# A change to a kernel

A Trainium2 kernel in raw Bass. Each change is traced through the code before it is run; then its result is given, and at the end why.

## The inputs

From the reference program:

~~~python
kernel_name = 'mk_xattn_ffn_d1_seqx_r4_0ca18f'
~~~

The reference program's inputs, by name, type and shape:

~~~text
x: float32 [16, 128, 1024]
ctx_4096: float32 [16, 128, 1024]
L0_xattn_Wq: float32 [512, 128]
L0_xattn_Wk: float32 [512, 128]
L0_xattn_Wv: float32 [512, 128]
L0_xattn_Wo: float32 [128, 512]
L0_xattn_bo: float32 [128]
L0_xattn_g: float32 [1, 128, 1]
L0_ffn_Wq: float32 [64, 1024]
L0_ffn_Wr: float32 [48, 64]
L0_ffn_aux_keys: float32 [256, 64]
L0_ffn_aux_values: float32 [256, 1024]
L0_ffn_Wvd: float32 [64, 1024]
L0_ffn_Wvu: float32 [1024, 64]
L0_ffn_Wu1: float32 [256, 1024]
L0_ffn_bu1: float32 [256]
L0_ffn_Wu2: float32 [1, 256]
L0_ffn_bu2: float32 [1]
L0_ffn_gate_w1: float32 []
L0_ffn_gate_bias: float32 []
L0_ffn_log_rel: float32 [256]
~~~

## The kernel

This version passes the check below. Parts that the changes do not touch are left out, as marked.

~~~python
import concourse.bass as bass
from concourse import mybir
from contextlib import ExitStack
F32 = mybir.dt.float32
F32R = mybir.dt.float32r
ALU = mybir.AluOpType
ACT = mybir.ActivationFunctionType
AX = mybir.AxisListType.X
P = 128
B = 16
C = 128
N = 1024
H, DH = 8, 64
HD = H * DH
T = HD // P
J = N // P
HALF = N // 2
PAIR = 2 * H
EARLY = 8
YB = 4
BY_VECTOR = 4
BLK = 32
QUAD = P // BLK
MOVED = 16 * QUAD * QUAD
LN_EPS = 1e-5
NORM_FLOOR = 1e-24
BOT, RDIM, NSLOT, TOPK, VB = 64, 48, 256, 8, 64
UH = N // 4
UQ = UH + BOT
NEG = -3.0e38
TAU_LOW, TAU_HIGH, EARLY_EXIT = 0.5, 2.0, 0.05
def wait(engine, sem, value):
    if value > 0:
        engine.wait_ge(sem, value)
def place(h):
    return (h % 2) * (H // 2) + h // 2
def attention_ffn_kernel(nc, x, ctx_rows, ctx_cols, WqT_raw, WkT_raw, Wv_rows, WoT_rows, bo_row, g_col, Wuq_cols,
# ... lines 38 to 40 left out
    with ctx:
        def sb(name, shape, dt=F32, scope=ctx):
            return scope.enter_context(nc.sbuf_tensor(name, shape, dt))
        def sem(name):
            return ctx.enter_context(nc.semaphore(name))
        X = sb("x_all", [P, B, N])
# ... lines 47 to 50 left out
        rstd2 = sb("rstd2", [P, B, 1])
        nb2 = sb("nb2", [P, B, 1])
        VV = sb("VV", [P, NSLOT // P, P])
        scoreB = sb("scoreB", [P, 2 * NSLOT])
        q_hd = sb("q_hd", [P, T, N])
        qs_sb = sb("qs_sb", [P, 2, N])
        mt_sb = sb("mt_sb", [P, 2, T, C])
# ... lines 58 to 92 left out
        U = sb("U", [P, H, C], scope=att)
# ... lines 94 to 105 left out
        ffn = ExitStack()
        Wuq_in = sb("Wuq_in", [P, J, UQ], scope=ffn)
        WuqT = [sb(f"WuqT{s}", [P, J, UQ], F32R, ffn) for s in ("_hi", "_lo")]
        q_rows = sb("q_rows", [P, B, P], scope=ffn)
        hbuf = sb("hbuf", [P, 2, N], scope=ffn)
        bu1 = sb("bu1", [P, UH], scope=ffn)
        hT = [sb(f"hT{s}", [P, 2, J, C], F32R, ffn) for s in ("_hi", "_lo")]
        Wu2 = sb("Wu2", [P, UH], scope=ffn)
        units = sb("units", [P, 2, UH], scope=ffn)
        query = sb("query", [P, B, C], scope=ffn)
        WvuT_in = sb("WvuT_in", [P, N], scope=ffn)
        WvuT_hi = sb("WvuT_hi", [P, N], F32R, ffn)
        WvuT_lo = sb("WvuT_lo", [P, N], F32R, ffn)
# ... lines 119 to 128 left out
        learned = sb("learned", [P, B, 1], scope=ffn)
        top8 = sb("top8", [P, 2, TOPK], scope=ffn)
        replaced = sb("replaced", [P, NSLOT], scope=ffn)
        outside = sb("outside", [P, NSLOT], scope=ffn)
        logits = sb("logits", [P, 2, NSLOT], scope=ffn)
        nlmax = sb("nlmax", [P, 2], scope=ffn)
        w_sb = sb("w_sb", [P, 2, NSLOT], scope=ffn)
# ... lines 136 to 144 left out
        y_out = q_hd
        def ps(name, shape):
            return ctx.enter_context(nc.psum_tensor(name, shape, F32))
# ... lines 148 to 153 left out
        def k_psum(b, i):
            return q_slot if b == 0 and i % 2 else k_slot
        def unit_psum(b):
            return gm if b < EARLY else turn[:, b % 2 * HALF:(b % 2 + 1) * HALF]
        def early_step(b, i):
            return 4 * (b - B - 1) + i
        small = [gm[:, :], ob[:, :]]
        w_psum = turn[:, 0:NSLOT]
        z_psum = turn[:, HALF:HALF + C]
        def score_psum(b):
            return k_slot[:, b * HALF:(b + 1) * HALF] if b < 2 else small[b % 2]
        def query_psum(b):
            return q_slot[:, b % 2 * HALF:b % 2 * HALF + P] if b >= B - 2 else small[b % 2][:, 0:P]
        def queries(b):
            if b == B:
                return range(B - 2, B)
            return range(2 * (b - EARLY - 1), 2 * (b - EARLY))
        def last_parts(b):
            return [slice(0, HALF), slice(HALF, N)] if b == B - 1 else [slice(0, N)]
        logtotal_psum = gm[:, HALF - 1:HALF]
        k_weights_in = sem("k_weights_in")
# ... lines 175 to 179 left out
        log_rel_in = sem("log_rel_in")
# ... lines 181 to 186 left out
        out_stored = [sem(f"out_stored{k}") for k in range(YB)]
# ... lines 188 to 198 left out
        score_ready = sem("score_ready")
# ... lines 200 to 255 left out
        y_done = sem("y_done")
        h_T = sem("h_T")
        hT_hi_done = sem("hT_hi_done")
        hT_lo_done = sem("hT_lo_done")
        units_prod = sem("units_prod")
        units_biased = sem("units_biased")
        rows_copied = sem("rows_copied")
        rows_T = sem("rows_T")
        query_done = sem("query_done")
        gelu_done = sem("gelu_done")
        gelu_weighted = sem("gelu_weighted")
        learned_done = sem("learned_done")
        gate_tanh = sem("gate_tanh")
# ... lines 269 to 271 left out
        scores = sem("scores")
        top_step = sem("top_step")
        masked = sem("masked")
        outside_done = sem("outside_done")
        logits_ready = sem("logits_ready")
        w_done = sem("w_done")
        w_T = sem("w_T")
# ... lines 279 to 285 left out
        f_scaled = sem("f_scaled")
        wrec_done = sem("wrec_done")
        oscale_done = sem("oscale_done")
        y_ready = sem("y_ready")
        y_last = sem("y_last")
        block = ctx.enter_context(nc.Block())
        PERIODS = B + 3
        TABLES, FFN_DMAS = 5, 5
        def has(b):
            return 0 <= b < B
        @block.sync
        def _(sp):
            def load_ctx(b):
                wait(sp, ctx_hi_done, b)
                wait(sp, ctx_lo_done, b)
                sp.dma_start(ctx_in[:, :], ctx_rows[b]).then_inc(ctx_loaded, 16)
            def load_ctxT(b):
                wait(sp, g_prod, 2 * (b - 1))
                sp.dma_start(ctxT[:, b % 2, :, :], ctx_cols[b]).then_inc(ctxT_in[b % 2], 16)
            def load_x(b):
                sp.dma_start(X[:, b, :], x[b]).then_inc(x_in[b % 2], 16)
            def move_k(b, half):
                sp.wait_ge(k_T, 4 * b + 2 * half + 2)
                wait(sp, g_prod, 2 * (b - 1) + half + 1)
                for q in range(QUAD):
                    for a in range(QUAD):
                        sp.dma_start(ekT[q * BLK:(q + 1) * BLK, 2 * half:2 * half + 2, a, :],
                                     kt[a * BLK:(a + 1) * BLK, 2 * half:2 * half + 2,
                                        q * J * BLK:(q + 1) * J * BLK]).then_inc(k_moved[half], 16)
# ... lines 315 to 336 left out
            for half in range(2):
                sp.wait_ge(k_moved[half], MOVED * B)
            sp.dma_start(Wuq_in[:, :, :], Wuq_cols).then_inc(wuq_in, 16)
            sp.dma_start(bu1[:, :], bu1_row.broadcast_to([P, UH])).then_inc(ffn_in, 16)
            sp.wait_ge(q_prod, 4 * B)
            sp.wait_ge(g_prod, 2 * B)
            sp.wait_ge(m_prod, B)
            for src, dst in ((Wu2_row.broadcast_to([P, UH]), Wu2[:, :]),
                             (bu2_row.broadcast_to([P, 1]), bu2[:, :]),
                             (gate_w_row.broadcast_to([P, 1]), gate_w[:, :]),
                             (gate_b_row.broadcast_to([P, 1]), gate_b[:, :])):
                sp.dma_start(dst, src).then_inc(ffn_in, 16)
            sp.dma_start(WvuT_in[:, :], WvuT_raw).then_inc(wvu_in, 16)
            for b in range(B - BY_VECTOR):
                sp.wait_ge(y_ready, b + 1)
                sp.dma_start(out[b], y_out[:, b % YB, :]).then_inc(out_stored[b % YB], 16)
            parts = 0
            for b in range(B - BY_VECTOR, B):
                for cols in last_parts(b):
                    parts += 1
                    sp.wait_ge(y_last, parts)
                    sp.dma_start(out[b][:, cols], y_out[:, b % YB, cols]).then_inc(out_stored[b % YB], 16)
            for k in range(YB):
                sp.wait_ge(out_stored[k], 16 * (B // YB + (k == YB - 1)))
        @block.tensor
        def _(pe):
            def product(dst, lhs, rhs):
                nc.tensor.matmul(dst, lhs[0], rhs[0], start=True, stop=False)
                nc.tensor.matmul(dst, lhs[1], rhs[0], start=False, stop=False)
                return nc.tensor.matmul(dst, lhs[0], rhs[1], start=False, stop=True)
            def k_tile(b, i):
                pe.wait_ge(ctx_lo_done, b + 1)
                wait(pe, k_exp, 4 * b + i - (b == 0))
                for n in range(2):
                    cols = slice(n * HALF, (n + 1) * HALF)
                    last = product(k_psum(b, i)[:, cols], [w[:, i * P:(i + 1) * P] for w in WkT],
                                   [ctx_hi[:, b % 2, cols], ctx_lo[:, b % 2, cols]])
                last.then_inc(k_prod, 1)
# ... lines 375 to 402 left out
            def m_product(b):
                pe.wait_ge(g_copied, b + 1)
                for h in range(H):
                    r = DH * (h % 2)
                    last = nc.tensor.matmul(gm[r:r + DH, (h // 2) * C:(h // 2 + 1) * C],
                                            g_sb[:, h * DH:(h + 1) * DH], U[:, place(h), :], start=True, stop=True)
                last.then_inc(m_prod, 1)
# ... lines 410 to 423 left out
            def o_turn(b):
                pe.wait_ge(o_scaled, b + 1)
                for j in range(J):
                    last = nc.tensor.transpose(turn[:, j * P:(j + 1) * P], o_sb[:, b % 2, j, :], ident[:, :])
                last.then_inc(o_T, 1)
            def head_products():
                pe.wait_ge(head_weights_in, 16 * 2)
                for h in range(H):
                    r = DH * (h % 2)
                    last = nc.tensor.matmul(turn[:, place(h) * C:(place(h) + 1) * C], Wv_in[r:r + DH, h // 2, :],
                                            WoT_in[r:r + DH, h // 2, :], start=True, stop=True)
                last.then_inc(u_prod, 1)
# ... lines 436 to 443 left out
            def score_product():
                pe.wait_ge(vv_copied, 1)
                pe.wait_ge(rk_copied, 1)
                nc.tensor.matmul(ob[0:BOT, 0:NSLOT], Wr_in, rkT, start=True, stop=True).then_inc(b1_prod, 1)
# ... lines 448 to 455 left out
            def hidden_products(b, k):
                pe.wait_ge(hT_hi_done, b + 1)
                pe.wait_ge(hT_lo_done, b + 1)
                before = b if b < EARLY else b - 1
                wait(pe, units_biased, before)
                wait(pe, rows_copied, before)
                dst = unit_psum(b)
                for j in range(J):
                    for n, (a, c) in enumerate(((0, 0), (1, 0), (0, 1))):
                        last = nc.tensor.matmul(dst[:, 0:UQ], hT[a][:, k, j, :], WuqT[c][:, j, :],
                                                start=(j == 0 and n == 0), stop=(j == J - 1 and n == 2))
                last.then_inc(units_prod, 1)
            def query_transpose(b, k):
                pe.wait_ge(rows_copied, max(b, EARLY - 1) + 1)
                wait(pe, query_done, b - 1)
                nc.tensor.transpose(query_psum(b), q_rows[:, b, :], ident[:, :]).then_inc(rows_T, 1)
            def score(b):
                pe.wait_ge(query_done, b + 1)
                if b >= 4:
                    pe.wait_ge(masked, b - 1)
                nc.tensor.matmul(score_psum(b), query[:, b, :], scoreB[:, :], start=True, stop=True).then_inc(scores, 1)
            def hidden_step(b):
                if b == EARLY + 5:
                    pe.wait_ge(logsum_done, 1)
                    pe.wait_ge(query_done, 2 * (b - EARLY - 1))
                    nc.tensor.matmul(logtotal_psum, ones[:, :], logsum[:, :], start=True, stop=True).then_inc(logtotal, 1)
                if b + 1 < B:
                    if b == 0:
                        pe.wait_ge(q_sub, 4 * B)
                    h_transpose(b + 1, (b + 1) % 2)
                if b < B:
                    if b == 0:
                        pe.wait_ge(mt_copied, B)
                        pe.wait_ge(wuq_hi, 1)
                        pe.wait_ge(wuq_lo, 1)
                    if b == EARLY:
                        pe.wait_ge(x1_done, B)
                    if b < B - 1:
                        hidden_products(b, b % 2)
                if b > EARLY:
                    if b == EARLY + 1:
                        pe.wait_ge(units_biased, EARLY)
                        pe.wait_ge(o_copied, 2 * B)
                        pe.wait_ge(query_ones, 1)
                    if b == EARLY + 5:
                        pe.wait_ge(normv_step, 1)
                    for n in queries(b):
                        query_transpose(n, n % 2)
                if b == B - 2:
                    pe.wait_ge(log_rel_in, 16 * 2)
                    for n in range(2):
                        score(n)
                if b == B - 1:
                    hidden_products(b, b % 2)
                    pe.wait_ge(query_done, B - 2)
                    for n in range(2, 4):
                        score(n)
            copies = {q_turn: (q_copied, 4), o_turn: (x1_done, 1)}
            used = []
            def take_turn(user, b, i=0):
                if used:
                    before, n = used.pop()
                    pe.wait_ge(copies[before][0], n)
                used.append((user, copies[user][1] * b + i + 1))
# ... lines 520 to 567 left out
            def w_transpose(b, k):
                pe.wait_ge(w_done, b + 1)
                wait(pe, wT_copied, b)
                for s in range(NSLOT // P):
                    last = nc.tensor.transpose(w_psum[:, s * C:(s + 1) * C], w_sb[:, k, s * P:(s + 1) * P],
                                               ident[:, :])
                last.then_inc(w_T, 1)
            def z_product(b, k):
                pe.wait_ge(wT_copied, b + 1)
                wait(pe, z_split, b)
                for s in range(NSLOT // P):
                    last = nc.tensor.matmul(z_psum, VV[:, s, :], wT[:, k, s, :], start=(s == 0),
                                            stop=(s == NSLOT // P - 1))
                last.then_inc(z_prod, 1)
            def f_product(b, k):
                pe.wait_ge(z_split, b + 1)
                if b == 0:
                    pe.wait_ge(logits_ready, 2)
                if b - 2 < B - BY_VECTOR:
                    wait(pe, f_scaled, b - 1)
                else:
                    pe.wait_ge(y_last, b - 2 - (B - BY_VECTOR) + 1)
                for n in range(2):
                    cols = slice(n * HALF, (n + 1) * HALF)
                    nc.tensor.matmul(slot[k][:, cols], zT[:, k, :], WvuT_hi[:, cols], start=True, stop=False)
                    last = nc.tensor.matmul(slot[k][:, cols], zT[:, k, :], WvuT_lo[:, cols], start=False, stop=True)
                last.then_inc(f_prod, 1)
            pe.wait_ge(units_biased, B)
            pe.wait_ge(rows_copied, B)
            pe.wait_ge(query_done, B)
            pe.wait_ge(wvu_hi, 1)
            pe.wait_ge(wvu_lo, 1)
            for i in range(1, B + 3):
                if 4 <= i + 1 < B:
                    score(i + 1)
                if has(i - 2):
                    z_product(i - 2, i % 2)
                if has(i - 1):
                    w_transpose(i - 1, (i - 1) % 2)
                if has(i - 3):
                    f_product(i - 3, (i - 3) % 2)
        @block.scalar
        def _(act):
            def ctx_high(b):
                act.wait_ge(ctx_loaded, 16 * (b + 1))
                wait(act, k_prod, 4 * (b - 1))
                nc.scalar.copy(ctx_hi[:, b % 2, :], ctx_in[:, :]).then_inc(ctx_hi_done, 1)
            def x_layernorm(b):
                act.wait_ge(x_rstd, b + 1)
                act.wait_ge(x_nb, b + 1)
                wait(act, x_split, b)
                nc.scalar.activation(xn[:, :], X[:, b, :], ACT.Identity, bias=nb[:, :],
                                     scale=rstd[:, :]).then_inc(x_norm, 1)
            def x_high(b):
                act.wait_ge(x_norm, b + 1)
                wait(act, q_prod, 4 * (b - 1))
                nc.scalar.copy(xn_hi[:, b % 2, :], xn[:, :]).then_inc(x_hi, 1)
            def k_exponential(b, i):
                act.wait_ge(k_max, 4 * b + i + 1)
                wait(act, k_T, 4 * b + i - 1)
                wait(act, krec_done, b - 1)
                nc.scalar.activation(ek[:, i % 2, :], k_psum(b, i)[:, :], ACT.Exp, bias=nkm[:, i:i + 1],
                                     accum_out=ksum[:, b % 2, i:i + 1]).then_inc(k_exp, 1)
            def g_copy(b):
                act.wait_ge(g_prod, 2 * (b + 1))
                wait(act, m_prod, b)
                nc.scalar.copy(g_sb[:, :], gm[:, :]).then_inc(g_copied, 1)
            def q_exponential(b, i):
                act.wait_ge(q_sub, 4 * b + i + 1)
                nc.scalar.activation(qs_sb[:, i % 2, :], qs_sb[:, i % 2, :], ACT.Exp).then_inc(q_exp, 1)
            def q_copy(b, i):
                act.wait_ge(q_T, 4 * b + i + 1)
                wait(act, o_prod, 4 * (b - 1) + i + 1)
                nc.scalar.copy(q_hd[:, :, 2 * i * P:2 * (i + 1) * P],
                               turn[:, :].rearrange("p (t n) -> p t n", t=T)).then_inc(q_copied, 1)
            def o_copy(b, half):
                act.wait_ge(o_prod, 4 * b + 2 * (half + 1))
                wait(act, o_T, b - 1)
                wait(act, l2_sum, 2 * b)
                nc.scalar.copy(o_sb[:, b % 2, 4 * half:4 * half + 4, :],
                               ob[:, :].rearrange("p (j c) -> p j c", c=C)).then_inc(o_copied, 1)
# ... lines 649 to 656 left out
            def mt_scale(b):
                act.wait_ge(m_prod, b + 1)
                act.wait_ge(kscale_done, b + 1)
                wait(act, o_prod, 4 * (b - 1))
                for t in range(T):
                    last = nc.scalar.mul(mt_sb[:, b % 2, t, :], gm[:, t * C:(t + 1) * C], kscale[:, t:t + 1])
                last.then_inc(mt_copied, 1)
            def h_scale(b, k):
                act.wait_ge(nb2_done, b + 1)
                wait(act, h_T, b - 1)
                wait(act, y_done, b - 1)
                nc.scalar.activation(hbuf[:, k, :], X[:, b, :], ACT.Identity, bias=nb2[:, b, :],
                                     scale=rstd2[:, b, :]).then_inc(h_done, 1)
            def hT_high(b, k):
                act.wait_ge(h_T, b + 1)
                wait(act, units_prod, b - 1)
                nc.scalar.copy(hT[0][:, k, :, :], slot[k][:, :].rearrange("p (j c) -> p j c", j=J)).then_inc(hT_hi_done, 1)
            def unit_gelu(b, k):
                act.wait_ge(units_biased, b + 1)
                nc.scalar.activation(units[:, k, :], units[:, k, :], ACT.Gelu_apprx_tanh).then_inc(gelu_done, 1)
            def unit_sum(b, k):
                act.wait_ge(gelu_weighted, b + 1)
                nc.scalar.activation(units[:, k, :], units[:, k, :], ACT.Identity,
                                     accum_out=learned[:, b, :]).then_inc(learned_done, 1)
            def hidden_step(b):
                if b == 0:
                    act.wait_ge(q_prod, 4 * B)
                    act.wait_ge(m_prod, B)
                    hT_high(0, 0)
                if b + 1 < B:
                    hT_high(b + 1, (b + 1) % 2)
                if has(b - 1):
                    unit_gelu(b - 1, (b - 1) % 2)
                if b + 2 < B:
                    h_scale(b + 2, b % 2)
                if b == EARLY + 3:
                    act.wait_ge(varh_step, 2)
                    nc.scalar.activation(logv[:, :], varh[:, :], ACT.Ln, bias=ones[:, 0:1]).then_inc(logv_done, 1)
                if 0 < b < B:
                    unit_sum(b - 1, (b - 1) % 2)
# ... lines 697 to 767 left out
            def softmax_exp(b, k):
                act.wait_ge(logits_ready, b + 1)
                wait(act, w_T, b - 1)
                nc.scalar.activation(w_sb[:, k, :], logits[:, k, :], ACT.Exp, bias=nlmax[:, k:k + 1],
                                     accum_out=wsum[:, b, :]).then_inc(w_done, 1)
            def wT_copy(b, k):
                act.wait_ge(w_T, b + 1)
                wait(act, z_prod, b - 1)
                nc.scalar.copy(wT[:, k, :, :].rearrange("p s c -> p (s c)"), w_psum).then_inc(wT_copied, 1)
            def zT_copy(b, k):
                act.wait_ge(z_prod, b + 1)
                wait(act, f_prod, b - 1)
                nc.scalar.copy(zT[:, k, :], z_psum).then_inc(z_copied, 1)
            def f_scale(b, k):
                act.wait_ge(oscale_done, b // 2 + 1)
                act.wait_ge(f_prod, b + 1)
                wait(act, out_stored[b % YB], 16 * (b // YB))
                nc.scalar.mul(y_out[:, b % YB, :], slot[k][:, :], oscale[:, b, :]).then_inc(f_scaled, 1)
            for i in range(1, B + 2):
                if has(i - 1):
# ... lines 788 to 791 left out
                    act.wait_ge(half3_done, 1)
                    nc.scalar.activation(ga[:, :], learned[:, :, 0], ACT.Tanh, bias=half3[:, 0:1],
                                         scale=0.5).then_inc(gate_tanh, 1)
                if i == 3:
                    act.wait_ge(gate_arg, 1)
                    nc.scalar.activation(gb[:, :], ga[:, :], ACT.Tanh, bias=half3[:, 2:3],
                                         scale=half3[:, 1:2]).then_inc(gate_tanh, 1)
                if 0 <= i - 4 < B - BY_VECTOR:
                    f_scale(i - 4, i % 2)
                if has(i - 2):
                    zT_copy(i - 2, i % 2)
                if has(i - 1):
                    wT_copy(i - 1, (i - 1) % 2)
        @block.gpsimd
        def _(pool):
            def ctx_low(b):
                pool.wait_ge(ctx_hi_done, b + 1)
                nc.gpsimd.tensor_tensor(ctx_lo[:, b % 2, :], ctx_in[:, :], ctx_hi[:, b % 2, :].bitcast(F32),
                                        ALU.subtract).then_inc(ctx_lo_done, 1)
            def rstd_pow(b):
                pool.wait_ge(x_mv, b + 1)
                wait(pool, x_norm, b)
                wait(pool, x_nb, b)
                nc.gpsimd.tensor_scalar(ve[:, :], mv1[:, 1:2], LN_EPS, None, ALU.add).then_inc(x_ve, 1)
                pool.wait_ge(x_ve, b + 1)
                nc.gpsimd.tensor_tensor(rstd[:, :], ve[:, :], half_neg[:, 0:1], ALU.pow).then_inc(x_rstd, 1)
            def x_low(b):
                pool.wait_ge(x_hi, b + 1)
                nc.gpsimd.tensor_tensor(xn_lo[:, b % 2, :], xn[:, :], xn_hi[:, b % 2, :].bitcast(F32),
                                        ALU.subtract).then_inc(x_split, 1)
            def q_scale(b, i):
                pool.wait_ge(q_rec, 4 * b + i + 1)
                e = qs_sb[:, i % 2, :].rearrange("p (m d) -> p m d", d=DH)
                nc.gpsimd.tensor_tensor(e, e, qrec[:, i % 2, :].unsqueeze(2).broadcast_to([P, PAIR, DH]),
                                        ALU.mult).then_inc(q_mul, 1)
            def mt_bias(b):
                pool.wait_ge(mt_copied, b + 1)
                pool.wait_ge(bo_halved, 1)
                nc.gpsimd.tensor_tensor(mt_sb[:, b % 2, 0, :], mt_sb[:, b % 2, 0, :], bo_bc[:, :],
                                        ALU.add).then_inc(mt_biased, 1)
# ... lines 832 to 839 left out
            def rstd2_pow(b):
                pool.wait_ge(mv2_done, b + 1)
                nc.gpsimd.tensor_scalar(ve2[:, :], mv2[:, b, 1:2], LN_EPS, None, ALU.add).then_inc(ve2_done, 1)
                pool.wait_ge(ve2_done, b + 1)
                nc.gpsimd.tensor_tensor(rstd2[:, b, :], ve2[:, :], half_neg[:, 0:1], ALU.pow).then_inc(rstd2_done, 1)
            def hidden_sum(b):
                pool.wait_ge(h_done, b + 1)
                nc.gpsimd.tensor_tensor(X[:, b, :], X[:, b, :], hbuf[:, b % 2, :], ALU.add).then_inc(y_done, 1)
# ... lines 848 to 886 left out
            rstd2_pow(B - 1)
            def output_scale(b):
                pool.wait_ge(wrec_done, b // 2 + 1)
                pool.wait_ge(gate_done, 1)
                nc.gpsimd.tensor_tensor(oscale[:, b:b + 2, :], wrec[:, b:b + 2, :], gate[:, b:b + 2, :],
                                        ALU.mult).then_inc(oscale_done, 1)
            for b in range(EARLY, B):
                hidden_sum(b)
                if b == EARLY + 2:
                    pool.wait_ge(wvu_hi, 1)
                    nc.gpsimd.tensor_tensor(WvuT_lo[:, :], WvuT_in[:, :], WvuT_hi[:, :].bitcast(F32),
                                            ALU.subtract).then_inc(wvu_lo, 1)
            output_scale(0)
            for b in range(B - BY_VECTOR):
                if b % 2 == 0:
                    output_scale(b + 2)
                pool.wait_ge(f_scaled, b + 1)
                pool.wait_ge(y_done, b + 1)
                nc.gpsimd.tensor_tensor(y_out[:, b % YB, :], y_out[:, b % YB, :], X[:, b, :],
                                        ALU.add).then_inc(y_ready, 1)
            output_scale(B - 2)
        @block.vector
        def _(dve):
            V = nc.vector
# ... lines 911 to 918 left out
            def x_bias(b):
                dve.wait_ge(x_rstd, b + 1)
                wait(dve, x_norm, b)
                V.scalar_tensor_tensor(nb[:, :], mv1[:, 0:1], -1.0, rstd[:, :], ALU.mult,
                                       ALU.mult).then_inc(x_nb, 1)
            def k_maximum(b, i):
                dve.wait_ge(k_prod, 4 * b + i + 1)
                V.tensor_reduce(nkm[:, i:i + 1], k_psum(b, i)[:, :], AX, ALU.max, negate=True).then_inc(k_max, 1)
            def k_turn(b, i):
                dve.wait_ge(k_exp, 4 * b + i + 1)
                wait(dve, k_moved[i // 2], MOVED * b)
                V.transpose(kt[:, i, :], ek[:, i % 2, :]).then_inc(k_T, 1)
            def k_scale(b):
                dve.wait_ge(k_exp, 4 * (b + 1))
                V.reciprocal(krec[:, :], ksum[:, b % 2, :]).then_inc(krec_done, 1)
                dve.wait_ge(krec_done, b + 1)
                wait(dve, mt_copied, b)
                V.tensor_scalar_mul(kscale[:, :], krec[:, :], float(DH) ** -0.5).then_inc(kscale_done, 1)
# ... lines 937 to 955 left out
            def residual(b):
                dve.wait_ge(o_T, b + 1)
                V.scalar_tensor_tensor(X[:, b, :], turn[:, :], gs[:, :], X[:, b, :], ALU.mult,
                                       ALU.add).then_inc(x1_done, 1)
            def statistics(b):
                dve.wait_ge(x1_done, b + 1)
                wait(dve, mv2_done, b)
                for s in range(2):
                    V.bn_stats(st2[:, 6 * s:6 * s + 6], X[:, b, s * HALF:(s + 1) * HALF]).then_inc(stats2, 1)
                dve.wait_ge(stats2, 2 * (b + 1))
                V.bn_aggr(mv2[:, b, :], st2[:, :]).then_inc(mv2_done, 1)
            def scale_bias(b):
                dve.wait_ge(rstd2_done, b + 1)
                dve.wait_ge(mv2_done, b + 1)
                V.scalar_tensor_tensor(nb2[:, b, :], mv2[:, b, 0:1], -1.0, rstd2[:, b, :], ALU.mult,
                                       ALU.mult).then_inc(nb2_done, 1)
            def hT_low(b, k):
                dve.wait_ge(hT_hi_done, b + 1)
                wait(dve, units_prod, b - 1)
                V.tensor_tensor(hT[1][:, k, :, :], slot[k][:, :].rearrange("p (j c) -> p j c", j=J),
                                hT[0][:, k, :, :].bitcast(F32), ALU.subtract).then_inc(hT_lo_done, 1)
            def unit_bias(b, k):
                dve.wait_ge(units_prod, b + 1)
                wait(dve, learned_done, b - 1)
                V.tensor_tensor(units[:, k, :], unit_psum(b)[:, 0:UH], bu1[:, :], ALU.add).then_inc(units_biased, 1)
            def query_rows(b):
                V.tensor_copy(q_rows[:, b, 0:BOT], unit_psum(b)[:, UH:UQ]).then_inc(rows_copied, 1)
            def query_copy(b, k):
                dve.wait_ge(rows_T, b + 1)
                V.tensor_copy(query[:, b, :], query_psum(b)).then_inc(query_done, 1)
            def unit_weights(b, k):
                dve.wait_ge(gelu_done, b + 1)
                V.tensor_tensor(units[:, k, :], units[:, k, :], Wu2[:, :], ALU.mult).then_inc(gelu_weighted, 1)
            def log_mean():
                dve.wait_ge(logtotal, 1)
                V.tensor_scalar(logmean[:, :], logtotal_psum, 1.0 / (B * C), 1e-6, ALU.mult, ALU.add).then_inc(normv_step, 1)
                dve.wait_ge(normv_step, 1)
                V.reciprocal(logrec[:, :], logmean[:, :]).then_inc(normv_step, 1)
                dve.wait_ge(normv_step, 2)
                V.tensor_scalar(varh[:, :], logv[:, :], logrec[:, :], 0.5, ALU.mult, ALU.mult).then_inc(normv_step, 1)
                dve.wait_ge(normv_step, 3)
                V.tensor_scalar_add(normv[:, :], varh[:, :], 1.25).then_inc(normv_step, 1)
            def gate_argument():
                dve.wait_ge(normv_step, 4)
                dve.wait_ge(gate_tanh, 1)
                V.scalar_tensor_tensor(gb[:, :], ga[:, :], 1.25, normv[:, :], ALU.mult, ALU.add).then_inc(gate_step, 1)
                dve.wait_ge(gate_step, 1)
                V.tensor_scalar(ga[:, :], gb[:, :], 0.0, 5.0, ALU.max, ALU.min).then_inc(gate_step, 1)
                dve.wait_ge(gate_step, 2)
                V.tensor_scalar(gb[:, :], ga[:, :], -TAU_LOW, 1.0 / (TAU_HIGH - TAU_LOW), ALU.add,
                                ALU.mult).then_inc(gate_step, 1)
                dve.wait_ge(gate_step, 3)
                V.tensor_scalar(ga[:, :], gb[:, :], 0.0, 1.0, ALU.max, ALU.min).then_inc(gate_arg, 1)
            def gate_value():
                dve.wait_ge(gate_tanh, 2)
                V.tensor_scalar(ga[:, :], gb[:, :], 0.5, 0.5, ALU.mult, ALU.add).then_inc(gate_step, 1)
                dve.wait_ge(gate_step, 4)
                V.scalar_tensor_tensor(gate[:, :, 0], ga[:, :], EARLY_EXIT, ga[:, :], ALU.is_ge,
                                       ALU.mult).then_inc(gate_done, 1)
            def top_max(b):
                dve.wait_ge(scores, b + 1)
                V.max(top8[:, b % 2, :], score_psum(b)[:, 0:NSLOT]).then_inc(top_step, 1)
            def top_replace(b):
                dve.wait_ge(top_step, 2 * b + 1)
                wait(dve, outside_done, b)
                V.match_replace(replaced[:, :], top8[:, b % 2, :], score_psum(b)[:, 0:NSLOT], NEG).then_inc(top_step, 1)
            def top_mask(b):
                dve.wait_ge(top_step, 2 * b + 2)
                wait(dve, masked, b)
                V.tensor_tensor(outside[:, :], replaced[:, :], score_psum(b)[:, 0:NSLOT],
                                ALU.is_equal).then_inc(outside_done, 1)
            def top_logits(b):
                dve.wait_ge(outside_done, b + 1)
                wait(dve, w_done, b - 1)
                V.scalar_tensor_tensor(logits[:, b % 2, :], outside[:, :], NEG, score_psum(b)[:, NSLOT:2 * NSLOT],
                                       ALU.mult, ALU.add).then_inc(masked, 1)
            def logit_max(b):
                dve.wait_ge(masked, b + 1)
                V.tensor_reduce(nlmax[:, b % 2:b % 2 + 1], logits[:, b % 2, :], AX, ALU.max,
                                negate=True).then_inc(logits_ready, 1)
            def weight_reciprocal(b):
                dve.wait_ge(w_done, b + 2)
                V.reciprocal(wrec[:, b:b + 2, :], wsum[:, b:b + 2, :]).then_inc(wrec_done, 1)
            def z_low(b, k):
                dve.wait_ge(z_copied, b + 1)
                V.tensor_tensor(zT[VB:P, k, :], z_psum[VB:P, :], zT[VB:P, k, :].bitcast(F32),
                                ALU.subtract).then_inc(z_split, 1)
            def finish(b, k):
                dve.wait_ge(oscale_done, b // 2 + 1)
                dve.wait_ge(f_prod, b + 1)
                dve.wait_ge(y_done, b + 1)
                wait(dve, out_stored[b % YB], 16 * (b // YB))
                for cols in last_parts(b):
                    V.scalar_tensor_tensor(y_out[:, b % YB, cols], slot[k][:, cols], oscale[:, b, :], X[:, b, cols],
                                           ALU.mult, ALU.add).then_inc(y_last, 1)
            def hidden_step(b):
                if b == 0:
                    dve.wait_ge(ffn_in, 16 * FFN_DMAS)
                    for half in range(2):
                        dve.wait_ge(k_moved[half], MOVED * B)
                    hT_low(0, 0)
                if b + 1 < B:
                    hT_low(b + 1, (b + 1) % 2)
                if b == B - 1:
                    top_max(0)
                    top_replace(0)
                    for n in queries(b):
                        query_copy(n, n % 2)
                    top_mask(0)
                    top_max(1)
                    top_logits(0)
                if b == B:
                    top_replace(1)
                    top_mask(1)
                    top_logits(1)
                if has(b - 1):
                    unit_weights(b - 1, (b - 1) % 2)
                if b == B - 1:
                    logit_max(0)
                if b == B:
                    logit_max(1)
                    top_max(2)
                if b < B:
                    unit_bias(b, b % 2)
                    query_rows(b)
                if EARLY < b < B - 1:
                    for n in queries(b):
                        query_copy(n, n % 2)
            def weights_low(weights, raw, done):
                dve.wait_ge(done, 1)
                V.tensor_tensor(weights[1][:, :], raw, weights[0][:, :].bitcast(F32), ALU.subtract).then_inc(done, 1)
            weights_low(WkT, WkT_in, k_weights)
            dve.wait_ge(ctx_hi_done, 1)
            V.tensor_tensor(ctx_lo[:, 0, :], ctx_in[:, :], ctx_hi[:, 0, :].bitcast(F32),
                            ALU.subtract).then_inc(ctx_lo_done, 1)
            x_statistics(0)
            weights_low(WqT, WqT_in, q_weights)
# ... lines 1093 to 1132 left out
            last.then_inc(half3_done, 1)
            V.tensor_tensor(varh[:, :], mv2[:, :, 1], rstd2[:, :, 0], ALU.mult).then_inc(varh_step, 1)
            dve.wait_ge(varh_step, 1)
            V.tensor_tensor(varh[:, :], varh[:, :], rstd2[:, :, 0], ALU.mult).then_inc(varh_step, 1)
            for b in range(EARLY, B + 1):
                if b == EARLY + 1:
# ... lines 1139 to 1143 left out
                if b == EARLY + 5:
                    log_mean()
                hidden_step(b)
            for i in range(2, B + 3):
                if i < B:
                    top_replace(i)
                if i == 2:
                    for n in queries(B):
                        query_copy(n, n % 2)
                if has(i - 3):
                    z_low(i - 3, (i - 3) % 2)
                if i < B:
                    top_mask(i)
                if i + 1 < B:
                    top_max(i + 1)
                if i < B:
                    top_logits(i)
                if i % 2 == 0 and i <= B:
                    weight_reciprocal(i - 2)
                if i < B:
                    logit_max(i)
                if i == 2:
                    gate_argument()
                if i == 3:
                    gate_value()
                if B - BY_VECTOR <= i - 4:
                    finish(i - 4, i % 2)
            finish(B - 1, (B - 1) % 2)
INPUTS = ["x", "ctx_4096", "L0_xattn_Wq", "L0_xattn_Wk", "L0_xattn_Wv", "L0_xattn_Wo", "L0_xattn_bo", "L0_xattn_g",
# ... lines 1173 to 1177 left out
    def tiles(m):
        return m.reshape(-1, P, m.shape[1]).transpose(1, 0, 2)
    def row(name):
        return a[name].reshape(1, -1)
# ... lines 1182 to 1207 left out
def kernel(**inputs):
# ... lines 1209 to 1213 left out
    aps = {n: nc.dram_tensor(n, a.shape, mybir.dt.from_np(a.dtype), kind="ExternalInput").ap()
           for n, a in arrays.items()}
    out = nc.dram_tensor("out", (B, C, N), F32, kind="ExternalOutput").ap()
# ... lines 1217 to 1220 left out
~~~

## The check

Each version is built for the chip and then run in the instruction-level simulator with its race detector on. The run must end, and the outputs must be finite and agree with the reference within bounds. A version can fail by a data race, a semaphore race, a deadlock, NaN or inf, wrong values, a read of memory that it has not written, or a refusal by the build. The simulator fills memory that was never written with NaN and refuses most reads of bytes that still belong to an earlier tile.

## Change 1, to the kernel above

~~~diff
--- before.py
+++ after.py
@@ -18,7 +18,7 @@
 PAIR = 2 * H
 EARLY = 8
 YB = 4
-BY_VECTOR = 4
+BY_VECTOR = (4, 8, 12, 13, 14, 15)
 BLK = 32
 QUAD = P // BLK
 MOVED = 16 * QUAD * QUAD
@@ -27,7 +27,7 @@
 BOT, RDIM, NSLOT, TOPK, VB = 64, 48, 256, 8, 64
 UH = N // 4
 UQ = UH + BOT
-NEG = -3.0e38
+FAR = 3.0e38
 TAU_LOW, TAU_HIGH, EARLY_EXIT = 0.5, 2.0, 0.05
 def wait(engine, sem, value):
     if value > 0:
@@ -51,7 +51,9 @@
         rstd2 = sb("rstd2", [P, B, 1])
         nb2 = sb("nb2", [P, B, 1])
         VV = sb("VV", [P, NSLOT // P, P])
-        scoreB = sb("scoreB", [P, 2 * NSLOT])
+        with ExitStack() as whole:
+            scoreB = sb("scoreB", [P, 2 * NSLOT], scope=whole)
+        score_lo = sb("score_lo", [P, 2 * NSLOT], F32R)
         q_hd = sb("q_hd", [P, T, N])
         qs_sb = sb("qs_sb", [P, 2, N])
         mt_sb = sb("mt_sb", [P, 2, T, C])
@@ -106,13 +108,15 @@
         ffn = ExitStack()
         Wuq_in = sb("Wuq_in", [P, J, UQ], scope=ffn)
         WuqT = [sb(f"WuqT{s}", [P, J, UQ], F32R, ffn) for s in ("_hi", "_lo")]
-        q_rows = sb("q_rows", [P, B, P], scope=ffn)
+        with ExitStack() as whole:
+            q_rows = sb("q_rows", [P, B, P], scope=whole)
+        query_lo = sb("query_lo", [P, B, C], F32R, ffn)
         hbuf = sb("hbuf", [P, 2, N], scope=ffn)
         bu1 = sb("bu1", [P, UH], scope=ffn)
         hT = [sb(f"hT{s}", [P, 2, J, C], F32R, ffn) for s in ("_hi", "_lo")]
         Wu2 = sb("Wu2", [P, UH], scope=ffn)
         units = sb("units", [P, 2, UH], scope=ffn)
-        query = sb("query", [P, B, C], scope=ffn)
+        query_hi = sb("query_hi", [P, B, C], F32R, ffn)
         WvuT_in = sb("WvuT_in", [P, N], scope=ffn)
         WvuT_hi = sb("WvuT_hi", [P, N], F32R, ffn)
         WvuT_lo = sb("WvuT_lo", [P, N], F32R, ffn)
@@ -129,7 +133,7 @@
         learned = sb("learned", [P, B, 1], scope=ffn)
         top8 = sb("top8", [P, 2, TOPK], scope=ffn)
         replaced = sb("replaced", [P, NSLOT], scope=ffn)
-        outside = sb("outside", [P, NSLOT], scope=ffn)
+        score_hi = sb("score_hi", [P, 2 * NSLOT], F32R, ffn)
         logits = sb("logits", [P, 2, NSLOT], scope=ffn)
         nlmax = sb("nlmax", [P, 2], scope=ffn)
         w_sb = sb("w_sb", [P, 2, NSLOT], scope=ffn)
@@ -168,6 +172,8 @@
             if b == B:
                 return range(B - 2, B)
             return range(2 * (b - EARLY - 1), 2 * (b - EARLY))
+        def own(b):
+            return sum((n in BY_VECTOR) == (b in BY_VECTOR) for n in range(b + 1))
         def last_parts(b):
             return [slice(0, HALF), slice(HALF, N)] if b == B - 1 else [slice(0, N)]
         logtotal_psum = gm[:, HALF - 1:HALF]
@@ -261,7 +267,9 @@
         units_biased = sem("units_biased")
         rows_copied = sem("rows_copied")
         rows_T = sem("rows_T")
+        query_hi_done = sem("query_hi_done")
         query_done = sem("query_done")
+        score_split = sem("score_split")
         gelu_done = sem("gelu_done")
         gelu_weighted = sem("gelu_weighted")
         learned_done = sem("learned_done")
@@ -272,7 +280,6 @@
         scores = sem("scores")
         top_step = sem("top_step")
         masked = sem("masked")
-        outside_done = sem("outside_done")
         logits_ready = sem("logits_ready")
         w_done = sem("w_done")
         w_T = sem("w_T")
@@ -347,15 +354,14 @@
                              (gate_b_row.broadcast_to([P, 1]), gate_b[:, :])):
                 sp.dma_start(dst, src).then_inc(ffn_in, 16)
             sp.dma_start(WvuT_in[:, :], WvuT_raw).then_inc(wvu_in, 16)
-            for b in range(B - BY_VECTOR):
-                sp.wait_ge(y_ready, b + 1)
-                sp.dma_start(out[b], y_out[:, b % YB, :]).then_inc(out_stored[b % YB], 16)
-            parts = 0
-            for b in range(B - BY_VECTOR, B):
-                for cols in last_parts(b):
-                    parts += 1
-                    sp.wait_ge(y_last, parts)
-                    sp.dma_start(out[b][:, cols], y_out[:, b % YB, cols]).then_inc(out_stored[b % YB], 16)
+            for b in range(B):
+                if b in BY_VECTOR:
+                    for n, cols in enumerate(last_parts(b)):
+                        sp.wait_ge(y_last, own(b) + n)
+                        sp.dma_start(out[b][:, cols], y_out[:, b % YB, cols]).then_inc(out_stored[b % YB], 16)
+                else:
+                    sp.wait_ge(y_ready, own(b))
+                    sp.dma_start(out[b], y_out[:, b % YB, :]).then_inc(out_stored[b % YB], 16)
             for k in range(YB):
                 sp.wait_ge(out_stored[k], 16 * (B // YB + (k == YB - 1)))
         @block.tensor
@@ -471,9 +477,14 @@
                 nc.tensor.transpose(query_psum(b), q_rows[:, b, :], ident[:, :]).then_inc(rows_T, 1)
             def score(b):
                 pe.wait_ge(query_done, b + 1)
+                pe.wait_ge(score_split, 2)
+                if b < 2:
+                    pe.wait_ge(hT_hi_done, B - 1)
+                    pe.wait_ge(hT_lo_done, B - 1)
                 if b >= 4:
                     pe.wait_ge(masked, b - 1)
-                nc.tensor.matmul(score_psum(b), query[:, b, :], scoreB[:, :], start=True, stop=True).then_inc(scores, 1)
+                product(score_psum(b), [query_hi[:, b, :], query_lo[:, b, :]],
+                        [score_hi[:, :], score_lo[:, :]]).then_inc(scores, 1)
             def hidden_step(b):
                 if b == EARLY + 5:
                     pe.wait_ge(logsum_done, 1)
@@ -490,6 +501,9 @@
                         pe.wait_ge(wuq_lo, 1)
                     if b == EARLY:
                         pe.wait_ge(x1_done, B)
+                    if b == B - 2:
+                        for n in range(2):
+                            score(n)
                     if b < B - 1:
                         hidden_products(b, b % 2)
                 if b > EARLY:
@@ -501,10 +515,6 @@
                         pe.wait_ge(normv_step, 1)
                     for n in queries(b):
                         query_transpose(n, n % 2)
-                if b == B - 2:
-                    pe.wait_ge(log_rel_in, 16 * 2)
-                    for n in range(2):
-                        score(n)
                 if b == B - 1:
                     hidden_products(b, b % 2)
                     pe.wait_ge(query_done, B - 2)
@@ -583,10 +593,10 @@
                 pe.wait_ge(z_split, b + 1)
                 if b == 0:
                     pe.wait_ge(logits_ready, 2)
-                if b - 2 < B - BY_VECTOR:
-                    wait(pe, f_scaled, b - 1)
-                else:
-                    pe.wait_ge(y_last, b - 2 - (B - BY_VECTOR) + 1)
+                if b == 1:
+                    pe.wait_ge(query_done, B)
+                if b >= 2:
+                    pe.wait_ge(y_last if b - 2 in BY_VECTOR else f_scaled, own(b - 2))
                 for n in range(2):
                     cols = slice(n * HALF, (n + 1) * HALF)
                     nc.tensor.matmul(slot[k][:, cols], zT[:, k, :], WvuT_hi[:, cols], start=True, stop=False)
@@ -594,18 +604,17 @@
                 last.then_inc(f_prod, 1)
             pe.wait_ge(units_biased, B)
             pe.wait_ge(rows_copied, B)
-            pe.wait_ge(query_done, B)
             pe.wait_ge(wvu_hi, 1)
             pe.wait_ge(wvu_lo, 1)
             for i in range(1, B + 3):
+                if has(i - 3):
+                    f_product(i - 3, (i - 3) % 2)
                 if 4 <= i + 1 < B:
                     score(i + 1)
                 if has(i - 2):
                     z_product(i - 2, i % 2)
                 if has(i - 1):
                     w_transpose(i - 1, (i - 1) % 2)
-                if has(i - 3):
-                    f_product(i - 3, (i - 3) % 2)
         @block.scalar
         def _(act):
             def ctx_high(b):
@@ -792,14 +801,14 @@
                     act.wait_ge(half3_done, 1)
                     nc.scalar.activation(ga[:, :], learned[:, :, 0], ACT.Tanh, bias=half3[:, 0:1],
                                          scale=0.5).then_inc(gate_tanh, 1)
-                if i == 3:
+                if has(i - 4) and i - 4 not in BY_VECTOR:
+                    f_scale(i - 4, i % 2)
+                if has(i - 2):
+                    zT_copy(i - 2, i % 2)
+                if i == 2:
                     act.wait_ge(gate_arg, 1)
                     nc.scalar.activation(gb[:, :], ga[:, :], ACT.Tanh, bias=half3[:, 2:3],
                                          scale=half3[:, 1:2]).then_inc(gate_tanh, 1)
-                if 0 <= i - 4 < B - BY_VECTOR:
-                    f_scale(i - 4, i % 2)
-                if has(i - 2):
-                    zT_copy(i - 2, i % 2)
                 if has(i - 1):
                     wT_copy(i - 1, (i - 1) % 2)
         @block.gpsimd
@@ -897,14 +906,14 @@
                     nc.gpsimd.tensor_tensor(WvuT_lo[:, :], WvuT_in[:, :], WvuT_hi[:, :].bitcast(F32),
                                             ALU.subtract).then_inc(wvu_lo, 1)
             output_scale(0)
-            for b in range(B - BY_VECTOR):
-                if b % 2 == 0:
+            for b in range(B):
+                if b % 2 == 0 and b + 2 < B:
                     output_scale(b + 2)
-                pool.wait_ge(f_scaled, b + 1)
-                pool.wait_ge(y_done, b + 1)
-                nc.gpsimd.tensor_tensor(y_out[:, b % YB, :], y_out[:, b % YB, :], X[:, b, :],
-                                        ALU.add).then_inc(y_ready, 1)
-            output_scale(B - 2)
+                if b not in BY_VECTOR:
+                    pool.wait_ge(f_scaled, own(b))
+                    pool.wait_ge(y_done, b + 1)
+                    nc.gpsimd.tensor_tensor(y_out[:, b % YB, :], y_out[:, b % YB, :], X[:, b, :],
+                                            ALU.add).then_inc(y_ready, 1)
         @block.vector
         def _(dve):
             V = nc.vector
@@ -980,9 +989,21 @@
                 V.tensor_tensor(units[:, k, :], unit_psum(b)[:, 0:UH], bu1[:, :], ALU.add).then_inc(units_biased, 1)
             def query_rows(b):
                 V.tensor_copy(q_rows[:, b, 0:BOT], unit_psum(b)[:, UH:UQ]).then_inc(rows_copied, 1)
-            def query_copy(b, k):
-                dve.wait_ge(rows_T, b + 1)
-                V.tensor_copy(query[:, b, :], query_psum(b)).then_inc(query_done, 1)
+            def query_split(b):
+                for n in b:
+                    dve.wait_ge(rows_T, n + 1)
+                    V.tensor_copy(query_hi[:, n, :], query_psum(n)).then_inc(query_hi_done, 1)
+                for n in b:
+                    dve.wait_ge(query_hi_done, n + 1)
+                    V.tensor_tensor(query_lo[:, n, :], query_psum(n), query_hi[:, n, :].bitcast(F32),
+                                    ALU.subtract).then_inc(query_done, 1)
+            def score_halves():
+                dve.wait_ge(score_ready, 2)
+                dve.wait_ge(log_rel_in, 16 * 2)
+                V.tensor_copy(score_hi[:, :], scoreB[:, :]).then_inc(score_split, 1)
+                dve.wait_ge(score_split, 1)
+                V.tensor_tensor(score_lo[:, :], scoreB[:, :], score_hi[:, :].bitcast(F32),
+                                ALU.subtract).then_inc(score_split, 1)
             def unit_weights(b, k):
                 dve.wait_ge(gelu_done, b + 1)
                 V.tensor_tensor(units[:, k, :], units[:, k, :], Wu2[:, :], ALU.mult).then_inc(gelu_weighted, 1)
@@ -1017,18 +1038,13 @@
                 V.max(top8[:, b % 2, :], score_psum(b)[:, 0:NSLOT]).then_inc(top_step, 1)
             def top_replace(b):
                 dve.wait_ge(top_step, 2 * b + 1)
-                wait(dve, outside_done, b)
-                V.match_replace(replaced[:, :], top8[:, b % 2, :], score_psum(b)[:, 0:NSLOT], NEG).then_inc(top_step, 1)
-            def top_mask(b):
+                wait(dve, masked, b)
+                V.match_replace(replaced[:, :], top8[:, b % 2, :], score_psum(b)[:, 0:NSLOT], FAR).then_inc(top_step, 1)
+            def top_logits(b):
                 dve.wait_ge(top_step, 2 * b + 2)
-                wait(dve, masked, b)
-                V.tensor_tensor(outside[:, :], replaced[:, :], score_psum(b)[:, 0:NSLOT],
-                                ALU.is_equal).then_inc(outside_done, 1)
-            def top_logits(b):
-                dve.wait_ge(outside_done, b + 1)
                 wait(dve, w_done, b - 1)
-                V.scalar_tensor_tensor(logits[:, b % 2, :], outside[:, :], NEG, score_psum(b)[:, NSLOT:2 * NSLOT],
-                                       ALU.mult, ALU.add).then_inc(masked, 1)
+                V.scalar_tensor_tensor(logits[:, b % 2, :], replaced[:, :], FAR, score_psum(b)[:, NSLOT:2 * NSLOT],
+                                       ALU.subtract, ALU.add).then_inc(masked, 1)
             def logit_max(b):
                 dve.wait_ge(masked, b + 1)
                 V.tensor_reduce(nlmax[:, b % 2:b % 2 + 1], logits[:, b % 2, :], AX, ALU.max,
@@ -1057,30 +1073,32 @@
                 if b + 1 < B:
                     hT_low(b + 1, (b + 1) % 2)
                 if b == B - 1:
-                    top_max(0)
-                    top_replace(0)
-                    for n in queries(b):
-                        query_copy(n, n % 2)
-                    top_mask(0)
-                    top_max(1)
-                    top_logits(0)
-                if b == B:
                     top_replace(1)
-                    top_mask(1)
+                    query_split(queries(b))
                     top_logits(1)
                 if has(b - 1):
                     unit_weights(b - 1, (b - 1) % 2)
+                if b == B - 2:
+                    top_max(0)
+                    top_replace(0)
+                    top_max(1)
+                    top_logits(0)
+                    logit_max(0)
                 if b == B - 1:
-                    logit_max(0)
-                if b == B:
                     logit_max(1)
-                    top_max(2)
                 if b < B:
                     unit_bias(b, b % 2)
                     query_rows(b)
                 if EARLY < b < B - 1:
-                    for n in queries(b):
-                        query_copy(n, n % 2)
+                    query_split(queries(b))
+                if b == EARLY + 2:
+                    score_halves()
+                if b == B:
+                    top_max(2)
+                    top_replace(2)
+                    top_max(3)
+                    top_logits(2)
+                    logit_max(2)
             def weights_low(weights, raw, done):
                 dve.wait_ge(done, 1)
                 V.tensor_tensor(weights[1][:, :], raw, weights[0][:, :].bitcast(F32), ALU.subtract).then_inc(done, 1)
@@ -1144,29 +1162,29 @@
                 if b == EARLY + 5:
                     log_mean()
                 hidden_step(b)
-            for i in range(2, B + 3):
+            gate_argument()
+            top_replace(3)
+            z_low(0, 0)
+            top_logits(3)
+            gate_value()
+            logit_max(3)
+            weight_reciprocal(0)
+            query_split(queries(B))
+            top_max(4)
+            for i in range(4, B + 3):
                 if i < B:
                     top_replace(i)
-                if i == 2:
-                    for n in queries(B):
-                        query_copy(n, n % 2)
-                if has(i - 3):
-                    z_low(i - 3, (i - 3) % 2)
-                if i < B:
-                    top_mask(i)
                 if i + 1 < B:
                     top_max(i + 1)
                 if i < B:
                     top_logits(i)
+                if has(i - 3):
+                    z_low(i - 3, (i - 3) % 2)
+                if i < B:
+                    logit_max(i)
                 if i % 2 == 0 and i <= B:
                     weight_reciprocal(i - 2)
-                if i < B:
-                    logit_max(i)
-                if i == 2:
-                    gate_argument()
-                if i == 3:
-                    gate_value()
-                if B - BY_VECTOR <= i - 4:
+                if i - 4 in BY_VECTOR:
                     finish(i - 4, i % 2)
             finish(B - 1, (B - 1) % 2)
 INPUTS = ["x", "ctx_4096", "L0_xattn_Wq", "L0_xattn_Wk", "L0_xattn_Wv", "L0_xattn_Wo", "L0_xattn_bo", "L0_xattn_g",
~~~

### Trace

1. Hunks in order.
- `BY_VECTOR` becomes a tuple of images; `NEG` becomes `FAR = 3.0e38`.
- `scoreB` goes into a scope that closes at once, and `score_lo` [P,512] F32R follows it. `q_rows` and `query_lo` do the same. `query` becomes `query_hi` (F32R), and `outside` becomes `score_hi`.
- `own(b)` is added. Semaphores `query_hi_done` and `score_split` are added and `outside_done` is removed.
- SP output stores wait on `y_last` or `y_ready` at `own(b)`.
- PE: `score` becomes a three-matmul `product` with more waits. Scores 0 and 1 move ahead of `hidden_products(14)`. `f_product` gets new waits, and the wait for `query_done` B before the loop goes. `f_product` moves to the top of the PE tail loop.
- ACT: the second tanh moves from i=3 to i=2, after `zT_copy`. `f_scale` is chosen by membership.
- Pool: the final add is chosen by membership.
- DVE: `query_split`, `score_halves`, and a two-step mask with `FAR`. Both `hidden_step` and the tail loop are reordered.

2. Overlays. `score_lo` takes the bytes of `scoreB`: both are 512 × 4 = 2048 bytes per partition, allocated directly after the release. `score_halves` waits `score_ready` 2 and `log_rel_in` 32, copies to `score_hi`, waits `score_split` 1, then writes `score_lo` from `scoreB` elementwise in place. The later reader, `score`, waits `score_split` 2. The lines that fill `scoreB` are left out, so the count of 2 on `score_ready` cannot be confirmed here.

3. `query_lo[:, n, :]` lies on `q_rows[:, n, :]`, 128 × 4 bytes each. Is row n overwritten before the transpose has read it? `query_split` first waits `rows_T` n+1, which is incremented by the transpose of row n. The row is therefore free by then.

4. `query_split` over a pair issues hi(n), hi(n+1), lo(n), lo(n+1). `query_done` now counts the lo steps, which are the last readers of `query_psum(n)`. `query_transpose(n)` waits `query_done` n-1, so for n from 2 to 13 the bank's earlier query, n-2, has been read twice. The pair's transposes need only earlier pairs, so there is no cycle here.

5. Mask arithmetic. At the eight replaced places FAR − FAR = 0, then the score is added. Elsewhere s − 3e38 rounds to −3e38, and adding the second half leaves about −3e38, finite in fp32. The exponential gives 0. `scalar_tensor_tensor` has one PSUM tensor input, within the one-PSUM-input rule for VectorE in the Trainium skill. `replaced` is rewritten only after `wait(dve, masked, b)`. This agrees with the old masking.

6. Scores 0 and 1 go to halves of `k_slot` at step 14. If `k_slot` is `slot[0]`, it last holds h of image 14, read by `hT_high(14)` and `hT_low(14)`. The added waits for `hT_hi_done` and `hT_lo_done` at B−1 = 15 cover both. `query_done` 1 and 2 come from DVE step 9 and `score_split` 2 from step 10, both earlier.

7. `own`. For b=0..3 it gives 1..4 of the non-vector set; b=4 gives 1 of the vector set; b=8 gives 2; b=15 gives 6, with its second half at 7. `finish` increments `y_last` five times for 4, 8, 12, 13, 14 and twice for 15. The counts match.

8. Start of the tail, run by hand. DVE `hidden_step(16)` does `top_max(2)`, `top_replace(2)`, `top_max(3)`, `top_logits(2)` and `logit_max(2)`; scores 2 and 3 come from PE step 15. `gate_argument` needs the first tanh, whose position is partly left out.
- ACT i=2 runs `zT_copy(0)` before it waits `gate_arg`. PE i=2 has issued `z_product(0)`.
- DVE then runs `top_replace(3)`, `z_low(0)` (so `z_split` = 1), `top_logits(3)` (`masked` = 4), `gate_value`, `logit_max(3)`, `weight_reciprocal(0)`, `query_split` of 14 and 15 (`query_done` = 16) and `top_max(4)`.
- PE i=3: `f_product(0)` waits `z_split` 1, which is met. Then `score(4)` waits `masked` 3, also met, and `scores` reaches 5. `z_product(1)` waits `wT_copied` 2 and `z_split` 1, and `w_transpose(2)` follows.
- `top_max(4)` waits `scores` 5 and passes.

9. Next trip. Does the moved `f_product` still find its `z_low` done?
- PE i=4 now opens with `f_product(1, 1)`, whose first line is `pe.wait_ge(z_split, b + 1)`, that is `z_split` >= 2. Only after it comes `score(5)`, which raises `scores` to 6.
- DVE i=4 runs `top_replace(4)`, which waits `top_step` 9 and `masked` 4, both met. Next is `top_max(5)`, whose line is `dve.wait_ge(scores, b + 1)`, that is `scores` >= 6. After that come `top_logits(4)` and only then `z_low(1, 1)`, the line that would make `z_split` 2.
- So PE holds before `score(5)` until `z_low(1)`, and DVE holds before `z_low(1)` until `score(5)`.

10. Could another line break the cycle? `scores` is incremented only in `score`, called for 0 and 1 at step 14, for 2 and 3 at step 15, and for i+1 in the tail; score 5 belongs to i=4 alone. `z_split` is incremented only in `z_low`, called for 0 ahead of the loop and for i−3 inside it from i=4. The pre-loop lines on DVE contain no `z_low(1)`. Each engine takes its own stream in program order, and a wait blocks everything after it; the one exception stated, weight loads pulled ahead, does not carry a matmul past a wait. In the old code PE did `score(i + 1)` first and DVE did `z_low` before `top_max(i + 1)`, so each order alone would have avoided it. Both moved.

11. Remaining places. `f_product(1)` also waits `query_done` 16, which protects `q_slot` and is met at that time. The Pool loop waits `wrec_done` and `f_scaled` in reachable order, but stands still once PE and DVE stop. The new F32R operands follow the same form as `hT` and `WvuT`. Net growth in SBUF is about 1 KiB per partition from `score_hi`, and the total cannot be formed from the printed lines.

12. Weighing. No printed line gives a race or a wrong value before the tail's i=4. The cycle between `f_product(1)` and `top_max(5)` does not depend on timing: neither wait can be met on any schedule. The forecast is that the simulator stops with PE waiting for `z_split` 2 and VectorE waiting for `scores` 6.

Verdict before the run: it deadlocks (chance of passing: 3 in 100).

### Result

The version deadlocked.

~~~text
DeadlockException: Deadlock detected!
simulate(): machine quiescent with 6 timeline(s) still parked — deadlock:
  Core 0: DVE waits for PE, PE waits for DVE.
  Core 0: DVE is stuck at I-8699 (Max, kernel.py:1038): scores (Sem206) is 5 and must be >= 6. PE I-4466 (Matmult, kernel.py:372) would add 1, but comes 8 instructions after I-4456, where PE is stuck; 10 more instructions would add to it.
  Core 0: PE is stuck at I-4456 (EventSemaphore, just before kernel.py:602): z_split (Sem215) is 1 and must be >= 2. DVE I-8704 (TensorTensor, kernel.py:1057) would add 1, but comes 3 instructions after I-8699, where DVE is stuck; 14 more instructions would add to it.
  Core 0: PL is stuck at I-6857 (EventSemaphore, just before kernel.py:900): wrec_done (Sem220) is 1 and must be >= 2. DVE I-8708 (Reciprocal, kernel.py:1054) would add 1, but comes 5 instructions after I-8699, where DVE is stuck; 6 more instructions would add to it.
  Core 0: SP is stuck at I-738 (DMACopy, kernel.py:364): y_ready (Sem222) is 0 and must be >= 1. PL I-6861 (TensorTensor, kernel.py:915) would add 1, but comes 3 instructions after I-6857, where PL is stuck; 9 more instructions would add to it.
  Core 0: ACT is stuck at I-6161 (EventSemaphore, just before kernel.py:789): z_prod (Sem213) is 2 and must be >= 3. PE I-4470 (Matmult, kernel.py:589) would add 1, but comes 11 instructions after I-4456, where PE is stuck; 13 more instructions would add to it.
~~~

## Trying a fix

Step 9 found this fault. The message has PE at z_split 1 of 2 before `f_product(1, 1)` and DVE at scores 5 of 6 in `top_max(5)`; PL, SP and ACT only follow. Issuing `score(i + 1)` first ends the cycle on every trip and keeps `f_product` ahead of `z_product`.

~~~diff
--- before.py
+++ after.py
@@ -608,8 +608,8 @@
             pe.wait_ge(wvu_lo, 1)
             for i in range(1, B + 3):
+                if 4 <= i + 1 < B:
+                    score(i + 1)
                 if has(i - 3):
                     f_product(i - 3, (i - 3) % 2)
-                if 4 <= i + 1 < B:
-                    score(i + 1)
                 if has(i - 2):
                     z_product(i - 2, i % 2)
~~~

`score(i + 1)` waits `masked` i, given by `top_logits(i - 1)` one trip earlier. `top_max(i + 1)` then passes, and `z_low(i - 3)` can free `f_product(i - 3)`; its `z_copied` comes from ACT's trip before. The `own` counts and `wrec_done` also resolve through the last trips. No count or space changes. The risks are a race or a wrong value hidden by the stop, or a left-out line, which weigh little. Chance of passing: 87 in 100.

The patched version passed the check.

The run confirms that the order `score(i + 1)`, `f_product`, `z_product` ends without a deadlock, a race or a wrong value in the simulator; the patched version was not run on a chip. It cures the fault and gives up only the place of `f_product` at the head of PE's trip. The forecast's claim about the last trips also leans on where the left-out ACT lines issue `softmax_exp`. The cycle also has a second place to mend: issuing `z_low(i - 3)` ahead of `top_max(i + 1)` on DVE would break it as well, but that was not run.

## Why change 1 failed

The rule that decides the case is that an engine never reaches code behind an unmet wait in its own stream, as the message shows. Before the change, PE issued the score ahead of `f_product`, and DVE ran `z_low` ahead of `top_max(i + 1)`. A chip would hang too: the Trainium skill's page on debugging hangs names an unsatisfiable set of semaphore waits as a cause. Not run there.

The trace in hindsight. The forecast was right, and step 9 decided it. Step 10's claim that either old order alone avoids the cycle is borne out for the PE order; the DVE order alone was not run. Step 6 assumed that `k_slot` is `slot[0]`, and step 2 could not see the fills of `scoreB`. The patched version keeps both overlays and the early scores, and the simulator accepts them there.

To carry over. When work is reordered on engines that wait for each other, write their streams side by side and check, for each wait, that the increment it needs does not come after a wait that needs, directly or through other engines, this engine's own later work.
